# A change to a kernel

A Trainium2 kernel in raw Bass. Each change is traced through the code before it is run; then its result is given, and at the end why.

## The inputs

The reference program's inputs, by name, type and shape:

~~~text
L0_attn_x: float32 [2, 2048, 256]
L0_attn_qkv_w: float32 [256, 768]
L0_attn_qkv_b: float32 [768]
L0_attn_out_w: float32 [256, 256]
L0_attn_out_b: float32 [256]
L0_ffn_g1: float32 [256]
L0_ffn_be1: float32 [256]
L0_ffn_mix_w: float32 [256, 256]
L0_ffn_mix_b: float32 [256]
L0_ffn_g2: float32 [256]
L0_ffn_be2: float32 [256]
L0_ffn_router_w: float32 [256, 8]
L0_ffn_w1: float32 [8, 256, 1024]
L0_ffn_b1: float32 [8, 1024]
L0_ffn_w2: float32 [8, 1024, 256]
L0_ffn_b2: float32 [8, 256]
~~~

## The kernel

This version passes the check below. Parts that the changes do not touch are left out, as marked.

~~~python
import concourse.bass as bass
from concourse import mybir
from contextlib import ExitStack
F32 = mybir.dt.float32
BF16 = mybir.dt.bfloat16
I32 = mybir.dt.int32
U32 = mybir.dt.uint32
ALU = mybir.AluOpType
ACT = mybir.ActivationFunctionType
AX = mybir.AxisListType
B, S, D = 2, 2048, 256
H, HD = 16, 16
E, F = 8, 1024
P = 128
BH = B * H
T = B * S
NT = T // P
KT = S // P
QC = S // 512
KC = D // P
# ... lines 21 to 26 stand in the diff
ROWS_M = ROWS + PARTS
EPS = 1e-5
GAP = 110.0
QUAD = 4
UNITS = H // QUAD
# ... lines 32 to 35 left out
EARLY_GROUPS = GROUPS - 2
# ... lines 37 to 40 left out
    def sb(self, name, shape, dtype):
        return self.stack.enter_context(self.nc.sbuf_tensor(name, shape, dtype))
    def ps(self, name, shape, dtype=F32):
        return self.stack.enter_context(self.nc.psum_tensor(name, shape, dtype))
    def sem(self, name):
        return self.stack.enter_context(self.nc.semaphore(name))
class Chain:
    def __init__(self, engine, sem, base=0):
        self.engine, self.sem, self.base, self.n = engine, sem, base, 0
    def then(self, instruction):
        instruction.then_inc(self.sem, 1)
        self.n += 1
        self.engine.wait_ge(self.sem, self.base + self.n)
def project(nc, dram, keep, hi_all):
    with ExitStack() as stack:
# ... lines 56 to 58 left out
        room = keep["w1_place"]
        raw = m.sb("qkv_raw", [P, KC + 1, H * 3 * HD], F32)
        trig = m.sb("trig", [P, 2, H, HD // 2], F32)
        trig_q = m.sb("trig_q", [P, 2, H, HD // 2], F32)
# ... lines 63 to 73 stand in the diff
        lower = [place.bitcast(BF16).rearrange("p (k t n) -> p k t n", k=4, t=PARTS - 1) for place in (
            room[:, lower_at:lower_at + lower_words], m.sb("qk_lower_odd", [P, lower_words], F32)[:, :])]
        rest = room[:, 3 * slot_words:3 * slot_words + 4 * 512].rearrange("p (k n) -> p k n", k=4)
        squares_at = 3 * slot_words + 4 * 512
        squares = room[:, squares_at:squares_at + 2 * 4 * 256].bitcast(BF16).rearrange("p (u k n) -> p u k n", u=2, k=4)
        select = m.sb("select", [P, KC, 4, 32], BF16)
        key_sum = m.sb("key_sum", [P, KC, GROUPS], F32)
        mean = m.sb("bd_mean", [P, B, KC], F32)
        key_mean = m.sb("bd_key_mean", [P, B, KC, 32], BF16)
        longest_in = m.sb("bd_longest_in", [P, GROUPS], F32)
        longest = m.sb("bd_longest", [P, B], F32)
        q_norm = m.sb("bd_q_norm", [P, B, 512], F32)
        bound = m.sb("bd_bound", [P, B, 512], F32)
        spread = m.sb("bd_spread", [P, B, 512], F32)
        negmid = m.sb("bd_negmid", [P, B, 512], BF16)
# ... lines 89 to 94 left out
        p_x = [m.ps(f"p_x{i}", [P, 512]) for i in range(KC)]
        p_qk = [m.ps(f"p_qk{i}", [P, 512]) for i in range(4)]
        p_v = [m.ps(f"p_v{i}", [P, 2, D]) for i in range(2)]
        p_mean = [p_v[0][:, :, :].rearrange("p a n -> p (a n)"), p_qk[0][:, :]]
        loaded_trig = m.sem("pj_loaded_trig")
        loaded_w = m.sem("pj_loaded_w")
# ... lines 101 to 104 left out
        filled = m.sem("pj_filled")
# ... lines 106 to 110 left out
        weights_rotated = m.sem("pj_weights_rotated")
        bias_turned = m.sem("pj_bias_turned")
        bias_ready = m.sem("pj_bias_ready")
        b1_turned = m.sem("pj_b1_turned")
        x_turned = m.sem("pj_x_turned")
        xT_ready = [m.sem(f"pj_xT_ready{i}") for i in range(KC)]
# ... lines 117 to 123 left out
        k_squared = m.sem("pj_k_squared")
# ... lines 125 to 132 left out
        negmid_ready = m.sem("bd_negmid_ready")
        mean_read = m.sem("bd_mean_read")
        narrow_ready = m.sem("bd_narrow_ready")
        counted = m.sem("bd_counted")
        stored = [[m.sem(f"pj_stored{u}{i}") for i in range(4)] for u in range(2)]
        stored_mid = m.sem("bd_stored_mid")
        x_rows = dram["x"].rearrange("b s c -> (b s) c")
        identity, v_all = keep["identity"], keep["v_all"]
        V_EARLY = QC
        def tokens(g):
            return slice(g * 512, (g + 1) * 512)
        with nc.Block() as block:
            @block.sync
            def _(sp):
                def load_x(g):
                    if g >= 2:
                        sp.wait_ge(x_turned, KC * (g - 1))
                    sp.dma_start(x_in[:, g % 2, :, :], x_rows[tokens(g), :].rearrange("(a p) n -> p a n", p=P)
                                 ).then_inc(loaded_x[g % 2], 16)
                def store_parts(g):
                    b, c = g // QC, g % QC
                    for ft in range(4):
                        sp.wait_ge(lo_ready, 4 * g + ft + 1)
                        rows = slice(b * D + (ft % 2) * P, b * D + (ft % 2) * P + P)
                        cols = slice(c * 512, (c + 1) * 512)
                        sp.dma_start(dram["qk"][ft // 2][0, rows, cols], hi_all[:, ft, tokens(g)]
                                     ).then_inc(stored[g % 2][ft], 16)
                        sp.dma_start(dram["qk"][ft // 2][1:, rows, cols].rearrange("t r n -> r t n"),
                                     lower[g % 2][:, ft, :, :]).then_inc(stored[g % 2][ft], 16)
                def store_negmid(b):
                    sp.wait_ge(negmid_ready, b + 1)
# ... lines 164 to 175 stand in the diff
                sp.dma_start(dram["negmax"][:, 1:, :].rearrange("h t n -> h (t n)"), zeros[:, :]
                             ).then_inc(stored_mid, 16)
                for g in range(GROUPS):
                    if g + 2 < GROUPS:
                        load_x(g + 2)
                    if g:
                        store_parts(g - 1)
                    if g == QC + 1:
                        for ft in range(2, 4):
                            for u in range(2):
                                sp.wait_ge(stored[u][ft], 32 * (QC // 2))
                    if g > QC:
                        first = 2 * (g - QC - 1)
# ... lines 189 to 199 stand in the diff
                    for u in range(2):
                        sp.wait_ge(stored[u][ft], 32 * (GROUPS // 2))
                sp.wait_ge(stored_mid, 16 * (1 + B * QC))
            @block.gpsimd
            def _(pool):
                g_ = nc.gpsimd
                for tile in (keep["identity"], keep["identity16"]):
                    g_.memset(tile[:, :], 0.0).then_inc(filled, 1)
                pool.wait_ge(filled, 2)
                for tile in (keep["identity"], keep["identity16"]):
# ... lines 210 to 212 left out
                g_.memset(select[:, :, :, :], 1.0).then_inc(filled, 1)
                for kc in range(KC):
                    pool.wait_ge(filled, 2 * kc + 3)
                    g_.affine_select(out=select[:, kc, :, :], in_=select[:, kc, :, :], compare_op=ALU.is_ge,
                                     fill=0.0, base=P * kc, pattern=[[0, 4], [-HD, 32]], channel_multiplier=1
                                     ).then_inc(filled, 1)
                    pool.wait_ge(filled, 2 * kc + 4)
                    g_.affine_select(out=select[:, kc, :, :], in_=select[:, kc, :, :], compare_op=ALU.is_ge,
                                     fill=0.0, base=HD - 1 - P * kc, pattern=[[0, 4], [HD, 32]],
                                     channel_multiplier=-1).then_inc(filled, 1)
                for g in range(GROUPS):
                    def square(ft):
# ... lines 225 to 228 left out
                        g_.tensor_tensor(squares[:, g % 2, ft, :], hi, hi, ALU.mult).then_inc(q_squared, 1)
                    def take_lowest(ft):
                        pool.wait_ge(mid_ready, 4 * g + ft + 1)
                        g_.tensor_tensor(lower[g % 2][:, ft, 1, :], rest[:, ft, :], lower[g % 2][:, ft, 0, :], ALU.subtract
# ... lines 233 to 239 left out
            def _(act):
                act.wait_ge(zeroed, 2)
                nc.scalar.activation(warm[:, 1:2], warm[:, 0:1], ACT.Sqrt).then_inc(warmed, 1)
                nc.scalar.activation(keep["k_rows"][ROWS:ROWS_M, quad(0), :],
# ... lines 244 to 250 stand in the diff
                    nc.scalar.activation(hi_all[:, ft, tokens(g)], p_qk[ft][:, :], ACT.Identity,
                                         bias=bias_qk[:, ft:ft + 1], accum_out=total).then_inc(hi_ready, 1)
                def take_mid(g, ft):
                    act.wait_ge(rest_ready, 4 * g + ft + 1)
                    if g >= 2:
                        act.wait_ge(stored[g % 2][ft], 32 * (g // 2))
                    nc.scalar.activation(lower[g % 2][:, ft, 0, :], rest[:, ft, :], ACT.Identity).then_inc(mid_ready, 1)
                def square(g, ft):
# ... lines 259 to 261 left out
                    nc.scalar.activation(squares[:, g % 2, ft, :], hi_all[:, ft, tokens(g)], ACT.Square
                                         ).then_inc(k_squared, 1)
# ... lines 264 to 270 left out
                act.wait_ge(bias_ready, 1)
                for g in range(GROUPS):
# ... lines 273 to 282 left out
                    square(g, 3)
                    take_mid(g, 3)
# ... lines 285 to 290 stand in the diff
                steps = Chain(dve, rot_step)
                v.memset(warm[:, :], 1.0).then_inc(zeroed, 1)
                v.memset(b_in[:, :], 0.0).then_inc(zeroed, 1)
                v.memset(ones[:, :], 1.0)
                heads = raw[:, :, :].rearrange("p s (h w) -> p s h w", w=3 * HD)
# ... lines 296 to 322 stand in the diff
                def take_rest(g, ft):
                    dve.wait_ge(hi_ready, 4 * g + ft + 1)
                    if g:
                        dve.wait_ge(lo_ready, 4 * (g - 1) + ft + 1)
                    v.scalar_tensor_tensor(rest[:, ft, :], p_qk[ft][:, :], bias_qk[:, ft:ft + 1],
                                           hi_all[:, ft, tokens(g)], ALU.add, ALU.subtract).then_inc(rest_ready, 1)
                def add_v(g, i):
                    b, c = g // QC, g % QC
                    dve.wait_ge(v_done, 2 * g + i + 1)
                    dst = v_all[:, b * H:(b + 1) * H, 4 * c + 2 * i:4 * c + 2 * i + 2, :]
                    v.tensor_tensor(dst.rearrange("p h a w -> p a h w"),
                                    p_v[i][:, :, :].rearrange("p a (h w) -> p a h w", w=HD),
                                    w_v[:, KC, :].rearrange("p (h w) -> p h w", w=HD).unsqueeze(1)
                                    .broadcast_to([P, 2, H, HD]), ALU.add).then_inc(v_ready, 1)
                def read_norms(g):
                    b, c = g // QC, g % QC
                    dve.wait_ge(normed, g + 1)
                    v.tensor_reduce(longest_in[:, g:g + 1], p_x[0][:, :], AX.X, ALU.max).then_inc(norms_read, 1)
# ... lines 341 to 352 left out
                def set_middle(b):
# ... lines 354 to 357 left out
                    v.scalar_tensor_tensor(spread[:, b, :], p_mean[b], 2.0, bound[:, b, :], ALU.mult, ALU.add
# ... lines 359 to 361 left out
                for i in range(2):
                    add_v(0, i)
                for g in range(GROUPS):
# ... lines 365 to 371 left out
                    take_rest(g, 3)
                    if g == QC + 2:
# ... lines 374 to 401 stand in the diff
                    pe.wait_ge(loaded_x[g % 2], 16 * (g // 2) + 16)
                    for kc in range(KC):
                        if g:
                            pe.wait_ge(xT_ready[kc], g)
                        if g >= 3:
                            pe.wait_ge(norms_read, 2 * (g - 2))
                        for a in range(GT):
                            last = nc.tensor.transpose(p_x[kc][:, a * P:(a + 1) * P],
                                                       x_in[:, g % 2, a, kc * P:(kc + 1) * P], identity[:, :])
                        last.then_inc(x_turned, 1)
                def take_v(g):
                    for kc in range(KC):
                        pe.wait_ge(xT_ready[kc], g + 1)
                    for i in range(2):
                        if g:
                            pe.wait_ge(v_ready, 2 * (g - 1) + i + 1)
# ... lines 418 to 424 stand in the diff
                    if g:
                        pe.wait_ge(rest_ready, 4 * (g - 1) + ft + 1)
# ... lines 427 to 433 stand in the diff
                    turns = min(g + 3, GROUPS)
                    for kc in range(KC):
                        pe.wait_ge(xT_ready[kc], turns)
                    if g:
                        pe.wait_ge(norms_read, 2 * g)
                    pe.wait_ge(q_squared, 2 * g + 2)
                    pe.wait_ge(k_squared, 2 * g + 2)
                    for out, first in ((p_x[0], 2), (p_x[1], 0)):
                        for kc in range(KC):
                            last = nc.tensor.matmul(out[:, :], select[:, kc, :, :].rearrange("p r h -> p (r h)"),
                                                    squares[:, g % 2, first + kc, :],
                                                    start=(kc == 0), stop=(kc == KC - 1))
                    last.then_inc(normed, 1)
                def average(b):
                    pe.wait_ge(mean_ready, b + 1)
                    if b == 0:
                        pe.wait_ge(v_ready, 2 * V_EARLY - 1)
                    else:
                        pe.wait_ge(rest_ready, 4 * GROUPS)
                    for kc in range(KC):
                        for c in range(QC):
                            last = nc.tensor.matmul(p_mean[b][32 * c:32 * c + 32, :], key_mean[:, b, kc, :],
                                                    hi_all[:, kc, tokens(b * QC + c)],
                                                    start=(kc == 0), stop=(kc == KC - 1))
                    last.then_inc(averaged, 1)
                pe.wait_ge(identity_ready, 2)
                turn_x(0)
                turn_x(1)
# ... lines 462 to 476 stand in the diff
                    take_qk(g, 3)
                    if g + 2 < GROUPS:
                        turn_x(g + 2)
                    if g == QC + 1:
                        average(0)
# ... lines 482 to 497 stand in the diff
def load_head(engine, dram, bh, q_rows, k_rows, loaded):
    for n, (part_q, part_k) in enumerate(zip(Q_ORDER, K_ORDER)):
        rows = slice(n * HD, (n + 1) * HD)
        engine.dma_start(q_rows[rows, :], dram["qk"][0][part_q, bass.ds(bh * HD, HD), :]).then_inc(loaded, 16)
        engine.dma_start(k_rows[rows, :], dram["qk"][1][part_k, bass.ds(bh * HD, HD), :]).then_inc(loaded, 16)
def maxima(nc, dram, keep):
    with ExitStack() as stack:
# ... lines 505 to 521 left out
        stored = m.sem("mx_stored")
        p_turn = p_s[0][:, 0:P // 2].bitcast(BF16)
        with nc.Block() as block:
            @block.sync
            def _(sp):
                wide = sp.value_load(keep["wide"][0:1, 0:1], min_val=0, max_val=P)
                with sp.If(wide > 0):
                    sp.sem_inc(stored, 16)
                    sp.sem_inc(parts_turned, 1)
                    with sp.Fori(0, BH) as bh:
# ... lines 532 to 534 left out
                        sp.dma_start(dram["negmax"][bass.ds(bh, 1), :, :].rearrange("o t (a n) -> (o t a) n", n=P),
                                     turned[:, :]).then_inc(stored, 16)
                    sp.wait_ge(stored, 16 * (BH + 1))
                    sp.dma_start(keep["q_rows"][0][ROWS:ROWS_M, :, :],
                                 dram["negmax"][0:QUAD, :, 0:512].rearrange("h t n -> t h n")).then_inc(stored, 16)
                    sp.wait_ge(stored, 16 * (BH + 2))
# ... lines 541 to 559 left out
            def _(dve):
                wide = dve.value_load(keep["wide"][0:1, 0:1], min_val=0, max_val=P)
                with dve.If(wide > 0):
                    nc.vector.memset(columns[:, :], 0.0)
                    with dve.Fori(0, BH) as bh:
# ... lines 565 to 577 left out
                        dve.wait_ge(stored, bh * 16 + 16)
                        nc.vector.tensor_copy(turned[:, :], p_turn[0:PARTS * KT, :]).then_inc(row_ready, 1)
def inverse_root(dve, steps, out, var, w):
    v, half, y = dve, w["half"], out
# ... lines 582 to 597 left out
        last = dve.bn_stats(w["stats"][:, a, :], inp[:, a, :])
# ... lines 599 to 614 left out
        last = dve.tensor_scalar(out[:, a, :], inp[:, a, :], w["rstd"][:, a:a + 1], w["shift"][:, a:a + 1],
                                 ALU.mult, ALU.add)
# ... lines 617 to 623 left out
def load_k(sp, dram, keep, b, q, pieces=range(len(K_ORDER))):
# ... lines 625 to 628 left out
def load_q_rows(sp, dram, keep, b, c, q):
    u, cols = q % 2, bass.ds(c * 512, 512)
    for n, part in enumerate(Q_ORDER):
        src = dram["qk"][0][part, (b * H + q * QUAD) * HD:(b * H + (q + 1) * QUAD) * HD, cols]
        sp.dma_start(keep["q_rows"][u][n * HD:(n + 1) * HD, :, :],
                     src.rearrange("(h w) n -> w h n", w=HD)).then_inc(keep["loaded_q"][u], 16)
    sp.dma_start(keep["q_rows"][u][ROWS:ROWS_M, :, :],
                 dram["negmax"][b * H + q * QUAD:b * H + (q + 1) * QUAD, :, cols]
                 .rearrange("h t n -> t h n")).then_inc(keep["loaded_q"][u], 16)
def attend_route_experts(nc, dram, keep):
# ... lines 639 to 644 left out
    LEAD = 2 * KT
    FIRST = (2, 0, 1)
    JOBS = 10
    OUT_AT = {14: (0, 0), 16: (0, 2), 18: (1, 0), 20: (1, 2)}
    NORM_AT = {48: 0, 52: 1}
    MIX_AT = {56: (0, 0), 58: (0, 2), 60: (1, 0), 62: (1, 2)}
# ... lines 651 to 656 stand in the diff
        k_rows = keep["k_rows"]
        probs_at = BH * KT * HD
# ... lines 659 to 667 left out
        small = m.ps("at_small", [P, 512])
        out_w = m.sb("rt_out_w", [P, KC, D], F32)
        mix_w = m.sb("rt_mix_w", [P, KC, D], F32)
# ... lines 671 to 680 stand in the diff
        logit = m.sb("rt_logit", [P, GT, E], F32)
        lmax = m.sb("rt_lmax", [P, GT], F32)
# ... lines 683 to 711 left out
        room = keep["place"]
# ... lines 713 to 718 left out
        xT = m.sb("ex_xT", [P, 2, KC, P], F32)
# ... lines 720 to 725 left out
        p_x = p_o[:, 0:KC * P].rearrange("p (s n) -> p s n", s=KC)
# ... lines 727 to 733 left out
        weighed = m.sem("at_weighed")
# ... lines 735 to 738 left out
        small_done = m.sem("at_small_done")
        small_read = m.sem("at_small_read")
        loaded_w = m.sem("rt_loaded_w")
# ... lines 742 to 770 left out
        stored = m.sem("cb_stored")
        sums = dram["rows_out"][0:T, :].rearrange("(p a) n -> p a n", p=P)
        out_rows = dram["out"].rearrange("b s c -> (b s) c").rearrange("(p a) n -> p a n", p=P)
        def piece(g):
# ... lines 775 to 781 left out
        xT_ready = m.sem("ex_xT_ready")
# ... lines 783 to 789 left out
        v_all = keep["v_all"]
        identity = keep["identity"]
        STEPS = 3 * LN_STEPS + 19
        LAST = GROUPS - 1
# ... lines 794 to 812 left out
                return {2: (0,), 3: (1,)}.get(g, ())
            return (g // PAIR,) if g % PAIR else ()
# ... lines 815 to 821 stand in the diff
                def load_q(b, c, q, unit):
                    sp.wait_ge(scored, unit * NG + NG)
                    load_q_rows(sp, dram, keep, b, c, q)
                def repack(unit):
                    if isinstance(unit, int) and unit < 0:
                        return
# ... lines 828 to 834 stand in the diff
                                     ).then_inc(repacked[q % 2], 16)
                def load_x(i):
                    sp.wait_ge(x_biased, i + 1)
                    sp.dma_start(x_in[:, :, :], x_rows[bass.ds(i * 512, 512), :].rearrange("(a p) n -> p a n", p=P)
                                 ).then_inc(loaded_x, 16)
# ... lines 840 to 843 left out
                sp.sem_inc(scored, 2 * NG)
# ... lines 845 to 856 left out
                for dst, src in ((out_w, "out_w"), (mix_w, "mix_w"), (router_w, "router_w")):
                    sp.dma_start(dst[:, :, :], dram[src].rearrange("(s p) n -> p s n", p=P)).then_inc(loaded_w, 16)
                repack(1)
                for k, name in enumerate(rows):
                    sp.wait_ge(scored, 2 * NG + 2 * NG + (k + 3) * (NG // 8))
                    sp.dma_start(rows[name][:, :], dram[name].partition_broadcast(P)).then_inc(loaded_w, 16)
# ... lines 863 to 922 left out
                sp.wait_ge(v_copied, GROUPS * UNITS)
# ... lines 924 to 930 left out
                sp.wait_ge(weighed, LAST * NR + 3 * KT + LEAD)
# ... lines 932 to 935 left out
                sp.wait_ge(weighed, GROUPS * NR + LEAD)
# ... lines 937 to 960 left out
                sp.wait_ge(sent, GROUPS + 1)
# ... lines 962 to 966 left out
                for g in range(PIECES):
                    sp.dma_start(final[:, piece(g), :], sums[:, piece(g), :]).then_inc(loaded_sum[g], 16)
                def store(g):
                    sp.dma_start(out_rows[:, piece(g), :], final[:, piece(g), :]).then_inc(stored, 16)
# ... lines 971 to 976 left out
                sp.wait_ge(stored, 16 * PIECES)
            @block.gpsimd
            def _(pool):
                def copy_v(unit, heads):
                    pool.wait_ge(weighed, unit * KT + KT)
# ... lines 982 to 1012 left out
                def send_beside(i, rounds, first):
                    for k, at_round in enumerate(rounds):
                        pool.wait_ge(weighed, (i + 2) * NR + at_round + LEAD)
                        send(i, first + k)
                def end_sending(i):
                    pool.wait_ge(scattered, (i + 1) * (16 * 2 * GT))
                    pool.sem_inc(sent, 1)
# ... lines 1020 to 1031 left out
                       ).then_inc(constants_ready, 1)
                g.memset(zero_rows[:, :], 0.0).then_inc(constants_ready, 1)
# ... lines 1034 to 1043 stand in the diff
                pool.sem_inc(sent, 1)
                pool.sem_inc(x_biased, 1)
                pool.sem_inc(kept_stored, 16)
                add_bias(0)
                for i in range(1, GROUPS):
# ... lines 1049 to 1092 left out
                pool.wait_ge(kept_stored, 16 * (GROUPS + 1))
# ... lines 1094 to 1100 left out
            def _(act):
                def exponentials(i, routed):
                    for n in range(NB):
                        act.wait_ge(scored, i * NB + scored_before(n) + 2 * NG)
                        act.wait_ge(weighed, i * NR + rounds_reading(held_before(n)) + LEAD)
# ... lines 1106 to 1123 left out
                def copy_xT(i, r):
                    act.wait_ge(x_turned, i + 1)
                    nc.scalar.activation(xT[:, r % 2, :, :], p_x[:, :, :], ACT.Identity).then_inc(xT_ready, 1)
# ... lines 1127 to 1144 left out
                act.sem_inc(y_scaled, 2)
# ... lines 1146 to 1169 left out
            def _(pe):
# ... lines 1171 to 1182 left out
                def weigh(i, q, kt):
# ... lines 1184 to 1191 left out
                    last.then_inc(weighed, 1)
                def turn(src, kc, job):
                    pe.wait_ge(small_read, job + 1)
# ... lines 1195 to 1197 left out
                    last.then_inc(small_done, 1)
# ... lines 1199 to 1203 left out
                def product(weights, moved, tiles, width, job, pieces):
                    for piece in pieces:
                        n, kc = piece // KC, piece % KC
                        a = tiles[n]
                        if piece == 0:
                            pe.wait_ge(small_read, job + 1)
                        last = quarters(small[:, n * width:(n + 1) * width], moved[:, kc, a * P:(a + 1) * P],
                                        weights[:, kc, :], kc == 0, kc == KC - 1)
                    done = pieces[-1] == len(tiles) * KC - 1
                    if done:
                        last.then_inc(small_done, 1)
                    return int(done)
                def count(i, job):
                    pe.wait_ge(both_ready, i + 1)
                    pe.wait_ge(small_read, job + 1)
                    quarters(small[:, 0:GT * E], lower, both[:, :, :], True, True)
                    quarters(small[:, GT * E:2 * GT * E], ones, both[:, :, :], True, True, lone=True
                             ).then_inc(small_done, 1)
                def route(i, at, job):
                    if at in OUT_AT:
                        half, first = OUT_AT[at]
# ... lines 1225 to 1231 left out
                    elif at in MIX_AT:
                        half, first = MIX_AT[at]
# ... lines 1234 to 1237 left out
                    elif at in ROUTER_AT:
                        first = ROUTER_AT[at]
                        return product(router_w, turned, range(GT), E, job, range(first, first + 4))
                    elif at == COUNT_AT:
                        count(i, job)
# ... lines 1243 to 1245 left out
                def attend(i, routed, is_last, job):
                    for n in range(NB):
# ... lines 1248 to 1250 left out
                        elif not is_last:
                            score(i + 1, FIRST[n + BUFFERS - NB])
                        q, g = n // NG, n % NG
                        for kt in rounds_at(g):
# ... lines 1255 to 1260 stand in the diff
                            turn_first(1)
                        if is_last and n == NB - 2:
                            hide(0, 0, 0)
                    return job
                def turn_first(r):
                    pe.wait_ge(loaded_rows[r], 16)
                    for kc in range(KC):
                        last = nc.tensor.transpose(p_x_first[:, r, kc, :], rows_now[:, r, kc * P:(kc + 1) * P],
                                                   identity[:, :])
                    last.then_inc(x_turned, 1)
                def turn_x(turn, r, i):
                    pe.wait_ge(loaded_rows[r], turn * 16 + 16)
                    pe.wait_ge(xT_ready, i)
                    for kc in range(KC):
                        last = nc.tensor.transpose(p_x[:, kc, :], rows_now[:, r, kc * P:(kc + 1) * P], identity[:, :])
                    last.then_inc(x_turned, 1)
                def hide(turn, r, i):
                    u, slot = r % 2, r % W1_RING
                    pe.wait_ge(xT_ready, i + 1)
# ... lines 1280 to 1298 left out
                def tile(turn, r, left, between=None):
# ... lines 1300 to 1302 left out
                    if isinstance(i, int) and i == 0:
                        pe.wait_ge(o_copied, GROUPS * UNITS + 1)
# ... lines 1305 to 1307 left out
                    if left > 3:
                        turn_x(turn + (r + 3) // XR, (r + 3) % XR, i + 3)
# ... lines 1310 to 1315 stand in the diff
                for n in FIRST:
                    score(0, n)
                attend(0, False, False, 0)
                pe.wait_ge(loaded_w, 16 * 9)
                pe.wait_ge(constants_ready, 8)
                for i in range(1, GROUPS - 1):
                    attend(i, True, False, first_job(i))
                job = attend(LAST, True, True, first_job(LAST))
                routed_job = [job]
# ... lines 1325 to 1328 left out
                pe.sem_inc(y_done, 2)
# ... lines 1330 to 1343 left out
            def _(dve):
                v = nc.vector
                class Job:
                    def __init__(self, first):
                        self.first, self.n = first, 0
                    def arrived(self):
                        dve.wait_ge(small_done, self.first + self.n + 1)
                        self.n += 1
                def copy_out(i, q):
                    unit = i * UNITS + q
                    dve.wait_ge(weighed, unit * KT + KT + LEAD)
# ... lines 1355 to 1364 left out
                    v.tensor_tensor(o_sb[q % 2][:, :], o_sb[q % 2][:, :], den[:, :], ALU.mult).then_inc(o_normed, 1)
                def route(i, steps, job, beside):
                    def turned_half(kc):
                        job.arrived()
                        v.tensor_copy(turned[:, kc, :], small[:, :]).then_inc(small_read, 1)
                    def add_total(out, half):
                        job.arrived()
                        tiles = slice(2 * half, 2 * half + 2)
                        v.tensor_tensor(out[:, tiles, :], small[:, :].rearrange("p (a n) -> p a n", a=2),
                                        total[:, tiles, :], ALU.add).then_inc(small_read, 1)
# ... lines 1375 to 1378 left out
                    dve.wait_ge(small_read, job.first + job.n + 1)
# ... lines 1380 to 1386 left out
                    if not beside:
                        dve.wait_ge(norm1_ready, i + 1)
                        v.tensor_tensor(total[:, :, :], x1[:, :, :], norm1[:, :, :], ALU.add).then_inc(total_ready, 1)
# ... lines 1390 to 1397 left out
                    dve.wait_ge(small_read, job.first + job.n + 1)
                    dve.sem_inc(x2_ready, 1)
                    if beside:
                        copy_out(i + 1, 1)
                    else:
                        v.tensor_tensor(total[:, :, :], x1[:, :, :], x2[:, :, :], ALU.add).then_inc(kept, 1)
# ... lines 1404 to 1418 left out
                    dve.sem_inc(shifted, 1)
                    dve.sem_inc(small_read, 1)
# ... lines 1421 to 1447 left out
                    job.arrived()
                    counts = small[:, 0:2 * GT * E].rearrange("p (n a e) -> p n a e", n=2, a=GT)
# ... lines 1450 to 1452 left out
                    dve.sem_inc(small_read, 1)
                    for n in range(2):
                        last = v.tensor_tensor(picked[:, n, :, :], chosen[:, n, :, :], place[:, :, :], ALU.mult)
# ... lines 1456 to 1461 left out
                dve.wait_ge(constants_ready, 8)
# ... lines 1463 to 1470 stand in the diff
                    steps = Chain(dve, step, (i - 1) * STEPS)
                    copy_out(i - 1, UNITS - 1)
                    route(i - 1, steps, job, True)
                    assert job.n == JOBS and steps.n == STEPS, (job.n, steps.n)
                job = Job(first_job(LAST))
# ... lines 1476 to 1479 left out
                route(LAST - 1, steps, job, True)
                job = Job(first_job(GROUPS))
                steps = Chain(dve, step, LAST * STEPS)
                dve.wait_ge(x_turned, 2)
                v.tensor_copy(xT[:, :, :, :], p_x_first[:, :, :, :]).then_inc(xT_ready, 2)
# ... lines 1485 to 1538 left out
def plan_rest(nc, dve, steps, carry, keep, scratch, ended, planned):
# ... lines 1540 to 1552 left out
    steps.then(v.scalar_tensor_tensor(row[:, :], used[:, 0:1].broadcast_to([P, EARLY]), float(P), row[:, :],
                                      ALU.mult, ALU.add))
    v.tensor_scalar(keep["tile_row"][:, EARLY:TILES], row[:, 0:rest], carry[:, E - 1:E], None, ALU.min
                    ).then_inc(planned, 1)
def program(nc, dram):
    with ExitStack() as stack:
        m = Mem(nc, stack)
        keep = {
            "identity": m.sb("identity", [P, P], F32),
# ... lines 1562 to 1566 left out
            "wide_ready": m.sem("wide_ready"),
            "loaded_k": [m.sem(f"loaded_k{q}") for q in range(UNITS)],
# ... lines 1569 to 1575 stand in the diff
        keep["q_rows"] = [keep["place"][:, 4 * S * UNITS - (2 - u) * QUAD * 256:][:, 0:QUAD * 256].bitcast(BF16)
                          .rearrange("p (h n) -> p h n", h=QUAD) for u in range(2)]
        keep["k_rows"] = keep["w1_place"].bitcast(BF16).rearrange("p (h n) -> p h n", h=H)
# ... lines 1579 to 1582 left out
_NAMES = {'x': 'L0_attn_x', 'qkv_w': 'L0_attn_qkv_w', 'qkv_b': 'L0_attn_qkv_b', 'out_w': 'L0_attn_out_w',
# ... lines 1584 to 1586 left out
def _trig_table():
    import numpy as np
    inv_freq = (1.0 / 10000.0 ** (np.arange(0, HD, 2, dtype=np.float32) / np.float32(HD))).astype(np.float32)
    angle = np.arange(H, dtype=np.float32)[:, None] * inv_freq[None, :]
    return np.stack([np.cos(angle), np.sin(angle)]).astype(np.float32).reshape(-1)
def kernel(**inputs):
# ... lines 1593 to 1597 left out
    arrays, dram = {}, {}
# ... lines 1599 to 1601 left out
    for name, a in arrays.items():
        dram[name[3:]] = nc.dram_tensor(name, a.shape, _mybir.dt.from_np(a.dtype), kind="ExternalInput").ap()
    dram["out"] = nc.dram_tensor("out_0", (B, S, D), F32, kind="ExternalOutput").ap()
    dram["qk"] = [nc.dram_tensor(f"{n}_parts", (PARTS, BH * HD, S), BF16, kind="Internal").ap() for n in "qk"]
    dram["negmax"] = nc.dram_tensor("negmax", (BH, PARTS, S), BF16, kind="Internal").ap()
    dram["rows_in"] = nc.dram_tensor("rows_in", (E * REGION, ROW), F32, kind="Internal").ap()
    dram["rows_out"] = nc.dram_tensor("rows_out", (2 * T + E * P, D), F32, kind="Internal").ap()
    dram["kept"] = nc.dram_tensor("kept", (T, D), F32, kind="Internal").ap()
# ... lines 1610 to 1612 left out
~~~

## The check

Each version is built for the chip and then run in the instruction-level simulator with its race detector on. The run must end, and the outputs must be finite and agree with the reference within bounds. A version can fail by a data race, a semaphore race, a deadlock, NaN or inf, wrong values, a read of memory that it has not written, or a refusal by the build. The simulator fills memory that was never written with NaN and refuses most reads of bytes that still belong to an earlier tile.

## Change 1, to the kernel above

~~~diff
--- before.py
+++ after.py
@@ -21,6 +21,8 @@
 GT = 4
 GROUPS = NT // GT
 PARTS = 3
+LATE = 2
+LATE_JOBS = 2 * LATE
 Q_ORDER = (0, 0, 0, 1, 1, 2)
 K_ORDER = (0, 1, 2, 0, 1, 0)
 ROWS = HD * len(Q_ORDER)
@@ -63,11 +65,12 @@
         rot_a = m.sb("rot_a", [P, KC + 1, H, HD // 2], F32)
         rot_b = m.sb("rot_b", [P, KC + 1, H, HD // 2], F32)
         w_qk = m.sb("w_qk", [P, KC + 1, 4, P], F32)
-        w_v = m.sb("w_v", [P, KC + 1, D], F32)
+        w_v = keep["w_v"]
         bias_qk = m.sb("bias_qk", [P, 4], F32)
         b_in = m.sb("b_in", [P, P], F32)
         XT = 4
-        xT = room[:, 0:XT * KC * 512].rearrange("p (u k n) -> p u k n", u=XT, k=KC)
+        xT_ring = room[:, 0:XT * KC * 512].rearrange("p (u k n) -> p u k n", u=XT, k=KC)
+        xT = [xT_ring[:, g % XT, :, :] for g in range(GROUPS - LATE)] + keep["late_xT"]
         x_in = room[:, 2 * slot_words:2 * slot_words + 2 * GT * D].rearrange("p (u a n) -> p u a n", u=2, a=GT)
         lower_at = 2 * slot_words + 2 * GT * D
         lower_words = 4 * (PARTS - 1) * 256
@@ -164,12 +167,12 @@
                     for c in range(QC):
                         sp.dma_start(dram["negmax"][b * H:(b + 1) * H, 0, c * 512:(c + 1) * 512],
                                      negmid[32 * c:32 * c + H, b, :]).then_inc(stored_mid, 16)
+                load_x(0)
+                sp.dma_start(raw[:, 0:KC, :], dram["qkv_w"].rearrange("(s p) n -> p s n", p=P)).then_inc(loaded_w, 16)
                 sp.dma_start(trig[:, :, :, :].rearrange("p t h j -> p (t h j)"),
                              dram["trig"].partition_broadcast(P)).then_inc(loaded_trig, 16)
-                sp.dma_start(raw[:, 0:KC, :], dram["qkv_w"].rearrange("(s p) n -> p s n", p=P)).then_inc(loaded_w, 16)
-                load_x(0)
+                load_x(1)
                 sp.dma_start(raw[:, KC, :], dram["qkv_b"].partition_broadcast(P)).then_inc(loaded_b, 16)
-                load_x(1)
                 sp.wait_ge(zeroed, 2)
                 sp.dma_start(b_in[0:lines, :], dram["b1"].rearrange("e (c p) -> (e c) p", p=P)).then_inc(loaded_b1, 16)
                 sp.wait_ge(zeros_ready, 1)
@@ -189,11 +192,6 @@
                         load_k(sp, dram, keep, 0, 0, range(first, first + 2))
                     if g == GROUPS - 1:
                         store_negmid(0)
-                        for ft in range(2):
-                            sp.wait_ge(stored[0][ft], 32)
-                        sp.wait_ge(k_squared, 2 * QC)
-                        sp.wait_ge(stored_mid, 16 * (1 + QC))
-                        load_q_rows(sp, dram, keep, 0, 0, 0)
                 store_parts(GROUPS - 1)
                 store_negmid(1)
                 for ft in range(4):
@@ -244,7 +242,7 @@
                                      warm[ROWS:ROWS_M, 0:1].unsqueeze(1).broadcast_to([PARTS, QUAD, S]), ACT.Identity)
                 def copy_xT(g, kc):
                     act.wait_ge(x_turned, KC * g + kc + 1)
-                    nc.scalar.activation(xT[:, g % XT, kc, :], p_x[kc][:, :], ACT.Identity).then_inc(xT_ready[kc], 1)
+                    nc.scalar.activation(xT[g][:, kc, :], p_x[kc][:, :], ACT.Identity).then_inc(xT_ready[kc], 1)
                 def take_hi(g, ft):
                     act.wait_ge(qk_done, 4 * g + ft + 1)
                     total = key_sum[:, ft - 2, g:g + 1] if ft >= 2 else None
@@ -285,6 +283,10 @@
                     if g + 2 < GROUPS:
                         copy_xT(g + 2, 0)
                 root(1)
+                for ft in range(2):
+                    act.wait_ge(stored[0][ft], 32)
+                act.wait_ge(stored_mid, 16 * (1 + QC))
+                load_q_rows(act, dram, keep, 0, 0, 0)
             @block.vector
             def _(dve):
                 v = nc.vector
@@ -296,27 +298,32 @@
                 wv_heads = w_v[:, :, :].rearrange("p s (h w) -> p s h w", w=HD)
                 dve.wait_ge(loaded_trig, 16)
                 steps.then(v.tensor_scalar(trig_q[:, :, :, :], trig[:, :, :, :], HD ** -0.5, None, ALU.mult))
+                def rotate(first, last):
+                    rows = slice(first, last)
+                    for n, table in enumerate((trig_q, trig)):
+                        cos = table[:, 0, :, :].unsqueeze(1).broadcast_to([P, last - first, H, HD // 2])
+                        sin = table[:, 1, :, :].unsqueeze(1).broadcast_to([P, last - first, H, HD // 2])
+                        u1 = heads[:, rows, :, n * HD:n * HD + 8]
+                        u2 = heads[:, rows, :, n * HD + 8:n * HD + 16]
+                        out = w_qk[:, rows, 2 * n:2 * n + 2, :].rearrange("p s t (h w) -> p s (t h) w", w=HD)
+                        a, b = rot_a[:, rows, :, :], rot_b[:, rows, :, :]
+                        v.tensor_tensor(a, u1, cos, ALU.mult)
+                        steps.then(v.tensor_tensor(b, u2, sin, ALU.mult))
+                        steps.then(v.tensor_tensor(out[:, :, :, 0:8], a, b, ALU.subtract))
+                        v.tensor_tensor(a, u2, cos, ALU.mult)
+                        steps.then(v.tensor_tensor(b, u1, sin, ALU.mult))
+                        done = v.tensor_tensor(out[:, :, :, 8:16], a, b, ALU.add)
+                        if n == 0:
+                            steps.then(done)
+                    done.then_inc(weights_rotated, 1)
                 dve.wait_ge(loaded_w, 16)
                 v.tensor_copy(wv_heads[:, 0:KC, :, :], heads[:, 0:KC, :, 2 * HD:]).then_inc(wv_ready, 1)
+                rotate(0, KC)
                 dve.wait_ge(loaded_b, 16)
-                for n, table in enumerate((trig_q, trig)):
-                    cos = table[:, 0, :, :].unsqueeze(1).broadcast_to([P, KC + 1, H, HD // 2])
-                    sin = table[:, 1, :, :].unsqueeze(1).broadcast_to([P, KC + 1, H, HD // 2])
-                    u1 = heads[:, :, :, n * HD:n * HD + 8]
-                    u2 = heads[:, :, :, n * HD + 8:n * HD + 16]
-                    out = w_qk[:, :, 2 * n:2 * n + 2, :].rearrange("p s t (h w) -> p s (t h) w", w=HD)
-                    v.tensor_tensor(rot_a[:, :, :, :], u1, cos, ALU.mult)
-                    steps.then(v.tensor_tensor(rot_b[:, :, :, :], u2, sin, ALU.mult))
-                    steps.then(v.tensor_tensor(out[:, :, :, 0:8], rot_a[:, :, :, :], rot_b[:, :, :, :], ALU.subtract))
-                    v.tensor_tensor(rot_a[:, :, :, :], u2, cos, ALU.mult)
-                    steps.then(v.tensor_tensor(rot_b[:, :, :, :], u1, sin, ALU.mult))
-                    last = v.tensor_tensor(out[:, :, :, 8:16], rot_a[:, :, :, :], rot_b[:, :, :, :], ALU.add)
-                    if n == 0:
-                        steps.then(last)
-                last.then_inc(weights_rotated, 1)
+                rotate(KC, KC + 1)
                 v.tensor_copy(wv_heads[:, KC, :, :], heads[:, KC, :, 2 * HD:]).then_inc(wv_ready, 1)
                 dve.wait_ge(bias_turned, 1)
-                v.tensor_copy(bias_qk[:, :], p_qk[0][:, :].rearrange("p (t n) -> p t n", t=4)[:, :, 0]
+                v.tensor_copy(bias_qk[:, :], p_qk[3][:, :].rearrange("p (t n) -> p t n", t=4)[:, :, 0]
                               ).then_inc(bias_ready, 1)
                 dve.wait_ge(wv_ready, 2)
                 bounding = Chain(dve, step)
@@ -374,28 +381,24 @@
                         set_middle(0)
                     if g + 2 < GROUPS:
                         dve.wait_ge(x_turned, KC * (g + 2) + 2)
-                        v.tensor_copy(xT[:, (g + 2) % XT, 1, :], p_x[1][:, :]).then_inc(xT_ready[1], 1)
+                        v.tensor_copy(xT[g + 2][:, 1, :], p_x[1][:, :]).then_inc(xT_ready[1], 1)
                     if g + 1 < V_EARLY:
                         for i in range(2):
                             add_v(g + 1, i)
-                for i in range(2):
-                    add_v(V_EARLY, i)
                 read_norms(GROUPS - 1)
                 find_longest(1)
                 for i in range(2):
-                    add_v(V_EARLY + 1, i)
+                    add_v(V_EARLY, i)
                 set_middle(1)
                 bounding.then(v.tensor_reduce(widest_of[:, :], widest[:, :], AX.X, ALU.max))
                 v.tensor_scalar(narrow[:, :], widest_of[:, :], GAP, None, ALU.is_le).then_inc(narrow_ready, 1)
                 for i in range(2):
-                    add_v(V_EARLY + 2, i)
+                    add_v(V_EARLY + 1, i)
                 dve.wait_ge(b1_turned, 1)
                 v.tensor_copy(keep["b1"][:, :, :].rearrange("p e c -> p (e c)"), p_qk[2][:, 0:lines])
                 dve.wait_ge(counted, 1)
                 v.tensor_scalar(keep["wide"][:, :], p_qk[1][:, 0:1], -1.0, float(P), ALU.mult, ALU.add
                                 ).then_inc(keep["wide_ready"], 1)
-                for i in range(2):
-                    add_v(V_EARLY + 3, i)
             @block.tensor
             def _(pe):
                 def turn_x(g):
@@ -418,7 +421,7 @@
                         for a in range(2):
                             tok = (2 * i + a) * P
                             for kc in range(KC):
-                                last = nc.tensor.matmul(p_v[i][:, a, :], xT[:, g % XT, kc, tok:tok + P],
+                                last = nc.tensor.matmul(p_v[i][:, a, :], xT[g][:, kc, tok:tok + P],
                                                         w_v[:, kc, :], start=(kc == 0), stop=(kc == KC - 1))
                         last.then_inc(v_done, 1)
                 def take_qk(g, ft):
@@ -427,7 +430,7 @@
                     for kc in range(KC):
                         pe.wait_ge(xT_ready[kc], g + 1)
                     for kc in range(KC):
-                        last = nc.tensor.matmul(p_qk[ft][:, :], w_qk[:, kc, ft, :], xT[:, g % XT, kc, :],
+                        last = nc.tensor.matmul(p_qk[ft][:, :], w_qk[:, kc, ft, :], xT[g][:, kc, :],
                                                 start=(kc == 0), stop=(kc == KC - 1))
                     last.then_inc(qk_done, 1)
                 def take_norms(g):
@@ -462,15 +465,16 @@
                 pe.wait_ge(wv_ready, 1)
                 take_v(0)
                 pe.wait_ge(weights_rotated, 1)
-                for ft in range(4):
-                    last = nc.tensor.transpose(p_qk[0][:, ft * P:(ft + 1) * P], w_qk[:, KC, ft, :], identity[:, :])
-                last.then_inc(bias_turned, 1)
-                pe.wait_ge(filled, 7)
                 for g in range(GROUPS):
-                    if g == 0:
-                        pe.wait_ge(bias_ready, 1)
                     take_qk(g, 0)
                     take_qk(g, 1)
+                    if g == 0:
+                        pe.wait_ge(weights_rotated, 2)
+                        for ft in range(4):
+                            last = nc.tensor.transpose(p_qk[3][:, ft * P:(ft + 1) * P], w_qk[:, KC, ft, :], identity[:, :])
+                        last.then_inc(bias_turned, 1)
+                        pe.wait_ge(filled, 7)
+                        pe.wait_ge(bias_ready, 1)
                     if g:
                         take_norms(g - 1)
                     take_qk(g, 2)
@@ -482,16 +486,14 @@
                     if g + 1 < V_EARLY:
                         take_v(g + 1)
                 pe.wait_ge(mean_read, 1)
+                take_norms(GROUPS - 1)
                 take_v(V_EARLY)
-                take_norms(GROUPS - 1)
+                average(1)
                 take_v(V_EARLY + 1)
-                average(1)
-                take_v(V_EARLY + 2)
                 pe.wait_ge(loaded_b1, 16)
                 nc.tensor.transpose(p_qk[2][:, 0:P], b_in[:, :], identity[:, :]).then_inc(b1_turned, 1)
                 pe.wait_ge(narrow_ready, 1)
                 nc.tensor.matmul(p_qk[1][:, 0:1], ones[:, :], narrow[:, :], start=True, stop=True).then_inc(counted, 1)
-                take_v(V_EARLY + 3)
 def quad(q):
     slot = (q + 1) % UNITS
     return slice(slot * QUAD, (slot + 1) * QUAD)
@@ -651,6 +653,7 @@
     SENT_AT = {80: 0, 84: 1}
     ROUTER_AT = {88: 0, 90: 4}
     COUNT_AT = 118
+    LATE_V_FROM, LATE_V_EVERY = 8, 7
     assert NB % RING == 2 and NB % BUFFERS == 2
     with ExitStack() as stack:
         m = Mem(nc, stack)
@@ -671,10 +674,9 @@
         router_w = m.sb("rt_router_w", [P, KC, E], F32)
         rows = {n: m.sb("rt_" + n, [P, D], F32) for n in ("out_b", "g1", "be1", "mix_b", "g2", "be2")}
         x_in = m.sb("rt_x_in", [P, GT, D], F32)
-        x1 = m.sb("rt_x1", [P, GT, D], F32)
-        norm1 = m.sb("rt_norm1", [P, GT, D], F32)
+        late_xT, w_v = keep["late_xT"], keep["w_v"]
+        x1, norm1, x2 = [keep["late"][:, u, :].rearrange("p (a n) -> p a n", a=GT) for u in range(LATE + 1)]
         total = m.sb("rt_total", [P, GT, D], F32)
-        x2 = m.sb("rt_x2", [P, GT, D], F32)
         sent_rows = m.sb("rt_sent_rows", [P, 2, GT, ROW], F32)
         turned = m.sb("rt_turned", [P, KC, 512], F32)
         w = norm_scratch(m, "rt_ln")
@@ -815,7 +817,12 @@
         def spread(name):
             return rows[name][:, :].unsqueeze(1).broadcast_to([P, GT, D])
         def first_job(i):
-            return (i - 1) * JOBS
+            return LATE_JOBS + (i - 1) * JOBS
+        def late_v(n):
+            k, off = divmod(n - LATE_V_FROM, LATE_V_EVERY)
+            if off or not 0 <= k < LATE * GT * KC:
+                return None
+            return k // (GT * KC), k // (2 * KC) % 2, k % (2 * KC)
         with nc.Block() as block:
             @block.sync
             def _(sp):
@@ -828,7 +835,7 @@
                     i, q = unit // UNITS, unit % UNITS
                     sp.wait_ge(o_normed, unit + 1)
                     if i:
-                        sp.wait_ge(small_done, (i - 1) * JOBS + 2)
+                        sp.wait_ge(small_done, first_job(i) + 2)
                     for h in range(QUAD):
                         row = (q % 2) * QUAD * HD + h * HD
                         sp.dma_start(heads_T[row:row + HD, q // 2, :], o_sb[q % 2][2 * HD * h:2 * HD * h + HD, :]
@@ -1034,10 +1041,10 @@
                 pool.wait_ge(constants_ready, 7)
                 g.memset(pad_home[:, :, 1:2], 0).then_inc(constants_ready, 1)
                 pool.wait_ge(v_ones, 2)
-                pool.sem_inc(weighed, LEAD)
                 copy_v(0, (0, 0))
                 for q in range(1, UNITS):
                     copy_v(q, (0, q))
+                pool.wait_ge(small_read, 1 + LATE_JOBS)
                 copy_v(UNITS, (1 // QC, 0))
                 pool.wait_ge(loaded_w, 16 * 9)
                 pool.sem_inc(kept, 1)
@@ -1255,6 +1262,9 @@
                             weigh(i, q, kt)
                         if routed:
                             job = job + route(i - 1, n, job)
+                        elif late_v(n):
+                            u, half, piece = late_v(n)
+                            job = job + product(w_v, late_xT[u], (2 * half, 2 * half + 1), D, job, (piece,))
                         if is_last and n == NB - 4:
                             pe.wait_ge(small_read, job + 1)
                             turn_first(0)
@@ -1310,6 +1320,7 @@
                     reduce(r, i)
                     if between:
                         between(2 * i + 2)
+                pe.sem_inc(weighed, LEAD)
                 pe.sem_inc(o_copied, 1)
                 pe.sem_inc(small_read, 1)
                 pe.sem_inc(h_ready, 4)
@@ -1463,8 +1474,20 @@
                 v.tensor_scalar(carry[:, :], iota_e[:, :], float(REGION), None, ALU.mult).then_inc(carry_ready, 1)
                 dve.wait_ge(carry_ready, 1)
                 dve.sem_inc(doubled, 1)
+                late = Job(0)
+                def add_late_v(j):
+                    g, half = GROUPS - LATE + j // 2, j % 2
+                    b, c = g // QC, g % QC
+                    late.arrived()
+                    dst = v_all[:, b * H:(b + 1) * H, 4 * c + 2 * half:4 * c + 2 * half + 2, :]
+                    v.tensor_tensor(dst.rearrange("p h a w -> p a h w"),
+                                    small[:, :].rearrange("p (a h w) -> p a h w", a=2, w=HD),
+                                    w_v[:, KC, :].rearrange("p (h w) -> p h w", w=HD).unsqueeze(1)
+                                    .broadcast_to([P, 2, H, HD]), ALU.add).then_inc(small_read, 1)
                 for q in range(UNITS - 1):
+                    add_late_v(q)
                     copy_out(0, q)
+                add_late_v(UNITS - 1)
                 dve.wait_ge(loaded_w, 16 * 9)
                 for i in range(1, LAST):
                     job = Job(first_job(i))
@@ -1569,7 +1592,10 @@
             "loaded_q": [m.sem(f"loaded_q{u}") for u in range(2)],
             "b1": m.sb("b1_turned", [P, E, F // P], F32),
             "place": m.sb("place", [P, 4 * S * UNITS], F32),
+            "late": m.sb("late", [P, LATE + 1, KC * 512], F32),
         }
+        keep["late_xT"] = [keep["late"][:, u, :].rearrange("p (k n) -> p k n", k=KC) for u in range(LATE)]
+        keep["w_v"] = keep["late"][:, LATE, 0:(KC + 1) * D].rearrange("p (s n) -> p s n", s=KC + 1)
         keep["w1_place"] = keep["place"][:, 0:2 * S * UNITS]
         keep["w2_place"] = keep["place"][:, 2 * S * UNITS:]
         keep["v_all"] = keep["w2_place"][:, 0:BH * KT * HD].rearrange("p (h a w) -> p h a w", h=BH, a=KT)
~~~

### Trace

1. Hunks in the diff's order.
- Constants `LATE = 2` and `LATE_JOBS = 4`.
- `w_v` and the last two `xT` groups move to `keep`. `xT` becomes a list of views.
- sp: start loads reordered, and the `load_q_rows` block with its waits is removed.
- act: `copy_xT` is indexed by group, and `load_q_rows` is issued after `root(1)` behind waits on `stored[0][0..1]` and `stored_mid`.
- dve: `rotate` is split into weight rows and bias row, `weights_rotated` reaches 2, the bias is read from `p_qk[3]`, and the `add_v` calls for groups 6 and 7 are removed.
- pe: the bias transposes move into g = 0, the tail is reordered, and two `take_v` calls are dropped.
- attend: `late_v`, `first_job` shifted by 4, `x1/norm1/x2` on `keep["late"]`, `weighed` LEAD raised by pe, a new pool wait, and `add_late_v` on dve.
- program: `late` holds 3 x 1024 words.

2. Views. The ring is `room[:, 0:4096]`: 4 slots of 1024 words, used by groups 0 to 5. Groups 6 and 7 go to `late[:, 0]` and `late[:, 1]`. `w_v` takes 3*256 = 768 of the 1024 words of `late[:, 2]`. For groups 2 to 7, `copy_xT(g, 0)` on act and the dve copy of kc = 1 write all of `xT[g]` under the same names. Does an early K load hit the ring? `quad(0)` is slot 1, heads 4 to 7, words 4096 to 8191 of `w1_place`. The ring ends at 4096, so no overlap.

3. Rotation. `rotate(0, 2)` and `rotate(2, 3)` use disjoint rows of `rot_a`, `rot_b` and `w_qk`. Within one call, the n = 0 add is followed by `steps.then(done)` before n = 1 rewrites `a`. The first `tensor_tensor` of each pair carries no increment, but a later dve instruction is waited on, as dve is strict FIFO. The n = 1 add raises `weights_rotated`. take_qk(0, 0) waits for 1 and needs rows 0 to KC-1. The bias transposes wait for 2. Closed.

4. Bias bank. At g = 0, pe writes `p_qk[0]`, `p_qk[1]`, then transposes into `p_qk[3]`, increments `bias_turned` and waits `bias_ready`. dve waits `bias_turned` 1, reads `p_qk[3]` and increments `bias_ready`. take_qk(0, 3) comes after that wait. Can this cycle? dve reaches the copy needing only `loaded_b` and its own steps, and act's `bias_ready` wait needs nothing from the later pe stream. No cycle.

5. Tail of the projection.
- pe order: `mean_read`, norms(7), v(4), average(1), v(5), b1, count.
- dve order: read_norms(7), longest(1), add_v(4), set_middle(1), narrow, add_v(5), b1, count.
- v(4) needs `v_ready` 7 and 8, from group 3. v(5) needs 9 and 10, from add_v(4), which precedes set_middle(1).
- average(1) writes `p_qk[0]` after `rest_ready` 32.
The two orders agree, so no deadlock shows.

6. Moved Q load, destination. `q_rows[0]` begins at word 32768 - 2048 = 30720 of `place`, offset 14336 in `w2_place`. The placement of `hi_all` is left out. If it lies in the second half of `w2_place`, those bytes are K tile 3 of batch 0, and the dropped `k_squared` wait matters. Is it covered? Before `root(1)` act has waited `x_turned` for group 7. turn_x(7) waits `norms_read` 10, so norms 0 to 4 ran behind `k_squared` 10, which is at least 8. The stores of those bytes are covered by take_mid(6, 3) and take_mid(7, 3), which wait for 96. Closed.

7. Moved Q load, source. Do other increments reach the waits? `stored[0][ft]` >= 32: take_mid(2, ft) already waits for 32 before group 2's stores can be released through `lo_ready`, so the group 0 increments come first.

8. `act.wait_ge(stored_mid, 16 * (1 + QC))` is a wait for 80. Increments: the zeros DMA gives 16, `store_negmid(0)` gives 4 x 16, `store_negmid(1)` gives 4 x 16, in total 144. In the old code sp waited for 80 at g = 7, before issuing `store_negmid(1)`, so only the first five DMAs could meet it. That sp wait is removed. sp now runs `store_negmid(0)`, `store_parts(7)`, `store_negmid(1)`, held only by `lo_ready` and `negmid_ready` 2.

9. Does anything else order `store_negmid(1)` after the first five completions? `negmid_ready` 2 comes from set_middle(1), whose printed inputs are `p_mean[1]` and `bound`, fed by norms(7), `root(1)` and average(1). act's new wait stands after `root(1)`, so it releases none of these. No printed wait on `stored_mid` lies on that path; part of set_middle is left out. sp's queue does not help. The Trainium skill's DMA page says completion is not FIFO per issuing engine, and two DMAs in flight on one semaphore can fill each other's count. Zeros plus three batch-0 stores plus one batch-1 store also gives 80. Then act reads `negmax` rows for heads 0 to 3 while a batch-0 store may still be landing. The suspicion stands: the wait can be met by different increments.

10. Late V in attention. n = 8, 15, ..., 113 gives k = 0 to 15. k = 0 is (0, 0, piece 0), k = 7 is (0, 1, piece 3), k = 15 is (1, 1, piece 3). Jobs 0 to 3 wait `small_read` 1 to 4. pe's initial increment supplies 1 and each `add_late_v` one more. Final value 5 equals `1 + LATE_JOBS`, and first_job(1) = 4 waits for 5. add_late_v(q) stands before copy_out(0, q), its job ending at n = 29, 57, 85, 113, beside rather than after the unit. Destination: groups 6 and 7, batch 1, rows 8 to 15. Batch 1 is read for the units of i = 4 onward, and pool waits for 5 before copy_v(UNITS). Closed.

11. Reuse of `late`. `x1`, `norm1` and `x2` are written by route(0), which dve reaches after add_late_v(3) has waited `small_done` 4, so pe's reads are over. The `w_v` bias read is earlier on dve and raises `small_read`, and in route dve waits for `small_read` at `job.first + job.n + 1` before it writes `x2`. `repack` uses `first_job(i) + 2`, consistent with the shift. `weighed` is now raised by LEAD on pe, before its own increments. No fault.

12. Weighing. Late V, the rotation split and the bank moves close. The fault met first is in the projection: `stored_mid` >= 80 on act, unordered with the increments of `store_negmid(1)`. The accompanying risk of reading `negmax` too early is its consequence, and the values may well be right in one run's timing. The forecast is a semaphore race; the remaining doubt is whether an unseen wait orders the second batch's stores.

Verdict before the run: it fails with a semaphore race (chance of passing: 27 in 100).

### Result

The version failed with a semaphore race.

~~~text
SemaphoreRace: SP (I-185) increments semaphore 155:bd_stored_mid from 80 to 96 and is not ordered after Activation (I-556)'s wait for it >= 80, which can be met by SP (I-168) (incremented it to 32), SP (I-169) (incremented it to 48), SP (I-170) (incremented it to 64), SP (I-171) (incremented it to 80) and also by SP (I-169) (incremented it to 48), SP (I-170) (incremented it to 64), SP (I-171) (incremented it to 80) and this update: on hardware the wait may pass after either.
~~~

## Trying a fix

Steps 8 and 9 found it: I-168 to I-171 are store_negmid(0), I-185 is the first store of store_negmid(1), and I-556 is act's wait for 80. Removing sp's own wait unordered them. sp must wait for 80 before store_negmid(1); act keeps the moved load.

~~~diff
--- before.py
+++ after.py
@@ -194,4 +194,5 @@
                         store_negmid(0)
                 store_parts(GROUPS - 1)
+                sp.wait_ge(stored_mid, 16 * (1 + QC))
                 store_negmid(1)
                 for ft in range(4):
~~~

Only the zeros DMA and the four batch-0 stores can bring stored_mid to 80, and sp issues all five before its new wait, so it cannot block. The later increments then follow the counted ones, and the closing total stays 144. The stored[0] waits are already ordered through take_mid(2, ft). Remaining doubt: a fault hidden behind this one, in left-out users of loaded_q, small_read or late. Chance of passing: 83 in 100.

The patched version passed the check.

The pass confirms that the wait before `store_negmid(1)` removes the reported race, and the check reports no second fault behind it; the patched version was not run on a chip. It is a cure: batch-1 stores are issued after all five counted DMAs have landed. It gives up any overlap of those stores with earlier `negmax` DMAs still in flight. act keeps the moved load, and `store_parts(GROUPS - 1)` is issued before the wait.

## Why change 1 failed

The rule that decides the case: an increment that a wait for at least a count did not count is safe when it is ordered after the wait, or after the increments that the wait counted. Before the change sp's own wait at g = 7 gave that order. Without it the load on a chip could read stale rows: the Trainium skill's page "DMA: Bandwidth & Descriptors" says that completion is not FIFO per issuing engine and that DMAs in flight on one semaphore can fill each other's count. Stale `negmax` rows on a chip: not run.

The trace in hindsight. The forecast before the change was run was right, and steps 8 and 9 decided it. The set that step 9 adds up is the one the message lists, except that the message does not name the zeros DMA, common to both sets. Step 4's "only" is too strong: before the bias copy dve also waits on `loaded_trig` and `loaded_w`, whose loads sp issues without a wait, so its conclusion stands. Step 6 rested on a guess at the left-out placement of `hi_all`; the patched version passes without the `k_squared` wait, which fits that step's conclusion. Step 9 rested on a partly left-out `set_middle`; the failing run settles that no unseen wait orders the second batch's stores. Step 7 fits the runs: neither message nor patch concerns the `stored[0]` waits, which stay as they were. The trace named no second fault, and none showed.

To carry over. When a wait on a semaphore is removed or moved to another engine, check every increment that a remaining wait for at least a count does not count, from whichever engine it comes: where it could help to meet the wait in place of a counted one, it must still be ordered after that wait or after the increments that the wait counted.
